# A change to a kernel

A Trainium2 kernel in raw Bass. Each change is traced through the code before it is run; then its result is given, and at the end why.

## The inputs

The reference program's inputs, by name, type and shape:

~~~text
x: float32 [64, 64, 256]
ctx_512: float32 [64, 64, 64]
L0_attn_Wq: float32 [16, 256, 16]
L0_attn_bq: float32 [16, 16]
L0_attn_Wk: float32 [4, 256, 16]
L0_attn_bk: float32 [4, 16]
L0_attn_Wv: float32 [4, 256, 16]
L0_attn_bv: float32 [4, 16]
L0_xattn_Wc: float32 [256, 256]
L0_xattn_bc: float32 [256]
L0_ffn_gate_weight: float32 [64, 256]
L0_ffn_Wg: float32 [64, 176, 256]
L0_ffn_Wu: float32 [64, 176, 256]
L0_ffn_Wd: float32 [64, 256, 176]
L0_ffn_Sg: float32 [352, 256]
L0_ffn_Su: float32 [352, 256]
L0_ffn_Sd: float32 [256, 352]
~~~

## The kernel

This version passes the check below. Parts that the changes do not touch are left out, as marked.

~~~python
import concourse.bass as bass
from concourse import mybir
from contextlib import ExitStack
F32 = mybir.dt.float32
BF16 = mybir.dt.bfloat16
I32 = mybir.dt.int32
U32 = mybir.dt.uint32
ALU = mybir.AluOpType
ACT = mybir.ActivationFunctionType
AX = mybir.AxisListType
B, S, E = 64, 64, 256
H, G, D = 16, 4, 16
NT = B * S // 128
GT = 4
NG = NT // GT
# ... lines 16 to 21 left out
FIRST, LAST = -12, 2 * NT + 10
# ... lines 23 to 35 left out
NB = NT * 128 // BT // 2
# ... lines 37 to 56 left out
class Ring:
    def __init__(self, uses):
        self.uses = uses
        self.at = {name: j for j, (name, _) in enumerate(uses)}
    def bank(self, name):
        return self.at[name] % NR
    def filled(self, name):
        return self.at[name] + 1
    def saved(self, name):
        j = self.at[name]
        who = self.uses[j][1]
        return who, sum(w == who for _, w in self.uses[:j + 1])
    def emptied(self, name):
        j = self.at[name] - NR
        return self.saved(self.uses[j][0]) if j >= 0 else None
# ... lines 72 to 76 left out
    return slice(NE * h, NE * (h + 1))
def weight_rows(g):
    h = 1 - (g - NG) // (NG // 2)
    return slice(NE * h, NE * (h + 1))
def half_blocks(g):
    i = (g - NG) % (NG // 2)
    return slice(GBL * i, GBL * (i + 1))
def half_cols(g):
    i = (g - NG) % (NG // 2)
    return slice(TOK * i, TOK * (i + 1))
def is_self(g):
    return 0 <= g < NG
def is_cross(g):
    return NG <= g < 2 * NG
def crossed(m):
    return NT <= m < 2 * NT
def routed(g):
    return NG <= g < 2 * NG
def ring_uses():
    uses = []
    for m in range(FIRST, LAST):
        if crossed(m - 2):
            uses.append((("OT", m - 2), "act"))
# ... lines 100 to 106 stand in the diff
            if is_self((m + 3) // 4):
                uses.append((("Q1", (m + 3) // 4), "act"))
            if is_cross((m + 3) // 4):
                uses.append((("XT1", (m + 3) // 4), "act"))
            if routed((m - 9) // 4):
                uses.append((("LT", (m - 9) // 4), "dve"))
            if routed((m - 13) // 4):
                uses.append((("WP", (m - 13) // 4), "dve"))
        elif m % 4 == 2:
            if is_self((m + 6) // 4):
                uses.append((("XT1", (m + 6) // 4), "act"))
            if is_self((m + 2) // 4):
                uses.append((("VT", (m + 2) // 4), "act"))
        elif m % 4 == 3:
            if 0 <= (m + 5) // 4 < 2 * NG:
                uses.append((("K", (m + 5) // 4), "act"))
            if routed((m - 7) // 4):
                uses += [(("XN0", (m - 7) // 4), "act"), (("XN1", (m - 7) // 4), "act")]
        else:
            if is_self((m + 4) // 4):
                uses.append((("Q0", (m + 4) // 4), "act"))
            if is_cross((m + 4) // 4):
                uses.append((("XT0", (m + 4) // 4), "act"))
            if routed((m - 8) // 4):
                uses.append((("LP", (m - 8) // 4), "act"))
    return uses
GE = 5
MC = [(0, 128), (128, 128), (256, MS - 256)]
AT = {2 * NT + k: (k,) for k in range(8)} | {2 * NT + 8: (8, 9)}
SAVED = 6
SOON = SAVED + 4
def attention_phase(nc, ctx, mem, w):
    def sem(name):
        return ctx.enter_context(nc.semaphore(f"a_{name}"))
    X, ident, ident_bf, mask, half_pow, zeros = (mem[k] for k in ("X", "ident", "ident_bf", "mask", "half_pow", "zeros"))
# ... lines 142 to 147 stand in the diff
                         "tmp2", "t8", "wa", "rmv", "rst", "rrstd", "rnmr"))
    s_in, s_x0, s_x, s_ctx, n_in, n_x = (w[k] for k in ("s_in", "s_x0", "s_x", "s_ctx", "n_in", "n_x"))
    s_st = sem("ln_stats")
    s_mv = sem("ln_meanvar")
    s_ve = sem("ln_vareps")
    s_pw = sem("ln_power")
    s_rs = sem("ln_rstd")
    s_xh = sem("ln_out")
# ... lines 156 to 161 stand in the diff
    s_vb = sem("values_cross")
    s_sc = sem("scores")
    s_mx = sem("score_max")
    s_sub = sem("score_shift")
    s_exp = sem("exp")
    s_pv = sem("pv")
    s_rc = sem("recip")
    s_att = sem("att")
    s_res = sem("residual")
    s_b = sem("bias_added")
    s_bq = sem("bias_scaled")
    s_zd = sem("dram_zeroed")
    s_c2 = [sem(f"ctx_groups{k}") for k in range(2)]
    s_rst = sem("route_stats")
    s_rmv = sem("route_meanvar")
    s_rve = sem("route_vareps")
    s_rpw = sem("route_power")
    s_rrs = sem("route_rstd")
    s_xn = sem("route_ln_out")
    s_row = [sem(f"rows_stored{k}") for k in range(2)]
    s_wst = [sem(f"weights_stored{k}") for k in range(2)]
    s_kept = sem("kept_scores")
    s_scaled = sem("scaled_scores")
# ... lines 185 to 199 left out
    saver = {"act": s_act, "dve": s_dve}
    ring = Ring(ring_uses())
    KDMA = 16 * H
    def bank(name):
        return banks[ring.bank(name)]
    def saved(name):
        who, count = ring.saved(name)
        return saver[who], count
    def emptied(name):
        who, count = ring.emptied(name)
        return saver[who], count
    with nc.Block() as block:
        @block.sync
        def _(sp):
            def block_keys(g):
                if is_self(g):
                    sp.wait_ge(s_k, g + 1)
                else:
                    sp.wait_ge(*saved(("K", g)))
# ... lines 219 to 229 left out
            def late_inputs():
                sp.dma_start(w["wc_sb"][:], w["wc"].rearrange("(c p) n -> p c n", p=128)).then_inc(s_ctx, 16)
# ... lines 232 to 241 left out
            rows = w["rows"][0:NT * 128, :].rearrange("(g t p) e -> g p t e", p=128, t=GT)
# ... lines 243 to 249 left out
            for g in range(1, NG):
                sp.dma_start(X[:, g * GT:(g + 1) * GT, :], x_rows[:, g * GT:(g + 1) * GT, :]).then_inc(s_x, 16)
            for g in range(2 * NG):
                if g == 1:
                    sp.wait_ge(s_clr, 1)
                if routed(g - 3):
                    store_rows(g - 3)
                if routed(g - 5):
# ... lines 258 to 261 left out
                if g == 1:
                    late_inputs()
                    sp.dma_start(w["rows"][NT * 128:, :], zeros[0:CAP, 0:E + NE]).then_inc(s_zd, 16)
                if 2 <= g <= NG + 1:
                    zero_rows(g - 2)
            for g in range(2 * NG, 2 * NG + 5):
# ... lines 268 to 272 left out
                if routed(g - 3):
                    store_rows(g - 3)
                if routed(g - 5):
# ... lines 276 to 281 left out
        def _(pe):
            def empty_bank(name):
                if ring.emptied(name):
                    pe.wait_ge(*emptied(name))
                return bank(name)
            def xt(g, v):
# ... lines 288 to 293 left out
                last.then_inc(s_fill, 1)
            def project(name, weight, g):
                out = empty_bank(name)
                pe.wait_ge(*saved(("XT1", g)))
                for c in range(2):
                    last = nc.tensor.matmul(out[:], weight(c), xhT[:, g % 2, c, :], start=c == 0, stop=c == 1)
                last.then_inc(s_fill, 1)
            def keys(g):
                if is_self(g):
                    project(("K", g), lambda c: w["wkv_sb"][:, c, :], g)
                else:
# ... lines 305 to 312 left out
                    last.then_inc(s_fill, 1)
            def queries(g, c):
                project((f"Q{c}", g), lambda e: w["wq_sb"][:, e, 128 * c:128 * (c + 1)], g)
            def values_t(g):
                out = empty_bank(("VT", g))
                pe.wait_ge(*saved(("K", g)))
# ... lines 319 to 321 left out
                last.then_inc(s_fill, 1)
            def scores(m):
                g, t = m // GT, m % GT
                cross = is_cross(g)
                if t == 0:
                    pe.wait_ge(s_kbd, KDMA * (g + 1))
                    pe.wait_ge(*saved(("XT1" if cross else "Q1", g)))
                if m >= 2:
                    pe.wait_ge(s_sub, m - 1)
                for c in range(2):
                    if not cross:
# ... lines 333 to 336 left out
                    for r, b in ((0, 0), (1, 0), (0, 1), (1, 1)):
                        rows = slice(64 * r, 64 * (r + 1))
                        at = 128 * t + 64 * b
                        last = nc.tensor.matmul(Sc[m % 2][64 * b:64 * (b + 1), r, 256 * c:256 * (c + 1)],
                                                qT[rows, g % 2, c, at:at + 64],
                                                kbd[g % 2][rows, c, 2 * t + b].rearrange("p h k -> p (h k)"),
                                                start=cross, stop=True)
                last.then_inc(s_sc, 1)
            def probs_t(m):
                pe.wait_ge(s_exp, m + 1)
                for v in range(2):
# ... lines 348 to 351 left out
                    last.then_inc(s_fill, 1)
            def pv(m):
                g, t = m // GT, m % GT
                if t == 0:
                    if is_cross(g):
                        pe.wait_ge(s_vb, 2 * (g - NG + 1))
                    else:
                        pe.wait_ge(*saved(("VT", g)))
                pe.wait_ge(*saved(("TP1", m)))
# ... lines 361 to 370 left out
            def out_t(m):
# ... lines 372 to 376 left out
                last.then_inc(s_fill, 1)
            def wc(m):
                out = empty_bank(("WC", m))
                pe.wait_ge(*saved(("OT", m)))
                for c in range(2):
                    last = nc.tensor.matmul(out[:, 0:E], oT[:, m % 2, c, :], w["wc_sb"][:, c, :],
                                            start=c == 0, stop=c == 1)
                last.then_inc(s_fill, 1)
            def xn_t(g):
                for c in range(2):
# ... lines 387 to 393 left out
                    last.then_inc(s_fill, 1)
            def logits(g):
                out = empty_bank(("LP", g))
                pe.wait_ge(*saved(("XN1", g)))
# ... lines 398 to 400 left out
                last.then_inc(s_fill, 1)
            def logits_t(g):
                out = empty_bank(("LT", g))
                pe.wait_ge(*saved(("LP", g)))
# ... lines 405 to 407 left out
                last.then_inc(s_fill, 1)
            def weights_t(g):
# ... lines 410 to 420 left out
                last.then_inc(s_fill, 1)
            def shared_up(k):
                i, u = k // 6, k % 6
                (m0, n), half = MC[u // 2], u % 2
                if k == 0:
                    pe.wait_ge(s_shw, 48)
                    pe.wait_ge(s_sub, 2 * NT)
                if u == 0:
                    pe.wait_ge(*saved(("XN1", NG + i)))
# ... lines 430 to 437 left out
            for m in range(FIRST, LAST):
                if 0 <= m - 1 < 2 * NT:
                    pv(m - 1)
                if 0 <= m + 1 < 2 * NT:
                    scores(m + 1)
                if crossed(m - 2):
                    out_t(m - 2)
                if 0 <= m < 2 * NT:
                    probs_t(m)
                if crossed(m - 2):
                    wc(m - 2)
                if m % 4 == 1:
# ... lines 450 to 455 left out
                    if routed((m - 9) // 4):
                        logits_t((m - 9) // 4)
                    if routed((m - 13) // 4):
# ... lines 459 to 464 left out
                elif m % 4 == 3:
                    if 0 <= (m + 5) // 4 < 2 * NG:
                        keys((m + 5) // 4)
                    if routed((m - 7) // 4):
                        xn_t((m - 7) // 4)
                else:
# ... lines 471 to 474 left out
                    if routed((m - 8) // 4):
# ... lines 476 to 479 left out
        def _(act):
            def normalize(g, t):
                act.wait_ge(s_rs, g + 1)
                if g >= 1:
                    act.wait_ge(s_fill, ring.filled((f"XT{t // 2}", g - 1)))
                nc.scalar.activation(xh[:, t, :], X[:, GT * (g % NG) + t, :], ACT.Identity,
                                     bias=nmr[:, g % 2, t:t + 1], scale=rstd[:, g % 2, t:t + 1]).then_inc(s_xh, 1)
            def xt(g, v):
                name = (f"XT{v}", g)
                act.wait_ge(s_fill, ring.filled(name))
                src = bank(name)[:].rearrange("p (t c q) -> p c t q", t=2, c=2)
                cols = slice(256 * v, 256 * (v + 1))
                if is_cross(g):
                    if v == 0:
                        act.wait_ge(s_sc, 4 * (g - 1))
                    nc.scalar.activation(qT[:, g % 2, :, cols].rearrange("p c (t q) -> p c t q", t=2), src,
                                         ACT.Identity, scale=SCALE).then_inc(s_act, 1)
                else:
                    nc.scalar.copy(xhT[:, g % 2, :, cols].rearrange("p c (t q) -> p c t q", t=2), src).then_inc(s_act, 1)
            def keys(g):
                name = ("K", g)
                act.wait_ge(s_fill, ring.filled(name))
                if g >= 1:
                    act.wait_ge(s_kbd, KDMA * g)
                src = bank(name)
                if is_cross(g):
                    for t in (0, 1):
                        last = nc.scalar.copy(kT[:].rearrange("p (u t q) -> p u t q", u=2, t=2)[:, :, t, :],
                                              src[64 * t:64 * (t + 1), 0:256].rearrange("p (u q) -> p u q", u=2))
                    last.then_inc(s_act, 1)
                else:
# ... lines 511 to 515 left out
                    nc.scalar.activation(vT[64:128], src.unsqueeze(2).to_broadcast([64, GB, 2, S]),
                                         ACT.Identity, bias=w["bkv_sb"][64:128, :]).then_inc(s_act, 1)
            def queries(g, c):
# ... lines 519 to 521 left out
                act.wait_ge(s_fill, ring.filled(name))
                nc.scalar.activation(qT[:, g % 2, c, :], bank(name)[:], ACT.Identity,
                                     scale=SCALE, bias=w["bqs_sb"][:, c:c + 1]).then_inc(s_act, 1)
            def values(g):
                name = ("VT", g)
                act.wait_ge(s_fill, ring.filled(name))
# ... lines 528 to 531 left out
                for h in range(2):
                    rows = slice(64 * h, 64 * (h + 1))
                    last = nc.scalar.copy(vbd[rows, g % 2, :, :, h, 0:D],
                                          bank(name)[rows, :].rearrange("p (b g d) -> p b g d", g=G, d=D))
                last.then_inc(s_act, 1)
            def out_t(m):
                name = ("OT", m)
                act.wait_ge(s_fill, ring.filled(name))
                nc.scalar.copy(oT[:, m % 2].rearrange("p c q -> p (c q)"), bank(name)[:, 0:E]).then_inc(s_act, 1)
            def probs(m):
                if m >= 2:
                    act.wait_ge(s_pv, m - 1)
                for v in range(2):
                    name = (f"TP{v}", m)
                    act.wait_ge(s_fill, ring.filled(name))
                    nc.scalar.copy(ET[:, m % 2, 4 * v:4 * v + 4].rearrange("p j q -> p (j q)"),
                                   bank(name)[:]).then_inc(s_act, 1)
            def route_norm(g):
                act.wait_ge(s_rrs, g - NG + 1)
                if g >= NG + 2:
                    act.wait_ge(s_row[g % 2], 16 * ((g - NG) // 2))
                    act.wait_ge(s_fill, ring.filled(("XN1", g - 2)))
                else:
                    act.wait_ge(s_fill, ring.filled(("Q1", g - 2 if g - 2 < NG else NG - 1)))
                for t in range(GT):
                    nc.scalar.activation(xhT[:, g % 2, t // 2, 256 * (t % 2):256 * (t % 2 + 1)],
                                         X[:, GT * (g - NG) + t, :], ACT.Identity,
                                         bias=rnmr[:, g % 2, t:t + 1], scale=rrstd[:, g % 2, t:t + 1]).then_inc(s_xn, 1)
            def xn_t(g):
                for c in range(2):
                    name = (f"XN{c}", g)
                    act.wait_ge(s_fill, ring.filled(name))
                    nc.scalar.copy(xnT[:, c, TOK * (g - NG):TOK * (g - NG + 1)], bank(name)[:]).then_inc(s_act, 1)
            def logits(g):
                name = ("LP", g)
                act.wait_ge(s_fill, ring.filled(name))
                if g >= NG + 1:
                    act.wait_ge(s_fill, ring.filled(("LT", g - 1)))
                nc.scalar.copy(logT[:], bank(name)[0:NE, :]).then_inc(s_act, 1)
            def logit_exp(g):
                act.wait_ge(*saved(("LT", g)))
                nc.scalar.activation(lg[:], lg[:], ACT.Exp).then_inc(s_ex, 1)
            def weights_t(g):
# ... lines 575 to 580 stand in the diff
            def first_keys():
                act.wait_ge(s_k, 1)
                for h in range(HH):
                    src = 16 * (2 + h // HQ)
                    act.dma_start(kbd[0][D * h:D * (h + 1), 1, :, h % HQ, :],
                                  kT[src:src + D, :].rearrange("p (b k) -> p b k", k=S)).then_inc(s_kbd, 16)
            def shared_save(k):
                n, half = MC[k // 2][1], k % 2
                act.wait_ge(s_shu, k + 1)
                nc.scalar.copy(mem["su" if half else "sg"][0:n, k // 2, :], mem["banks"][(k + 2) % 4][0:n, :]).then_inc(s_shs, 1)
            act.wait_ge(s_in, n_in)
            nc.scalar.mul(w["bqs_sb"][:], w["bq_sb"][:], SCALE).then_inc(s_bq, 1)
            act.wait_ge(s_bq, 1)
            for m in range(FIRST, LAST):
                if crossed(m - 2):
# ... lines 596 to 601 stand in the diff
                    route_norm((m - 6) // 4)
                if m % 4 == 0 and is_self((m + 8) // 4):
                    normalize((m + 8) // 4, 0)
                    normalize((m + 8) // 4, 1)
                if m % 4 == 1 and is_self((m + 7) // 4):
                    normalize((m + 7) // 4, 2)
                    normalize((m + 7) // 4, 3)
                if m % 4 == 3 and is_cross((m + 5) // 4):
                    normalize((m + 5) // 4, 0)
                    normalize((m + 5) // 4, 1)
                if m % 4 == 0 and is_cross((m + 4) // 4):
                    normalize((m + 4) // 4, 2)
                    normalize((m + 4) // 4, 3)
                if m % 4 == 1:
                    if is_self((m + 7) // 4):
                        xt((m + 7) // 4, 0)
                elif m % 4 == 2:
                    if is_self((m + 6) // 4):
                        xt((m + 6) // 4, 1)
                elif m % 4 == 3:
                    if 0 <= (m + 5) // 4 < 2 * NG:
                        keys((m + 5) // 4)
                if 0 <= m + 1 < 2 * NT:
                    exp(m + 1)
                if m % 4 == 1:
# ... lines 627 to 630 left out
                    if routed((m - 13) // 4):
# ... lines 632 to 635 left out
                elif m % 4 == 3:
                    if routed((m - 7) // 4):
                        xn_t((m - 7) // 4)
                else:
# ... lines 640 to 643 left out
                    if routed((m - 8) // 4):
# ... lines 645 to 649 left out
        def _(dve):
            def stats(g, t):
# ... lines 652 to 657 left out
                nc.vector.bn_stats(st[:, t, :], X[:, GT * (g % NG) + t, :]).then_inc(s_st, 1)
# ... lines 659 to 661 left out
                dve.wait_ge(s_st, 4 * g + t + 1)
                nc.vector.bn_aggr(mv[:, g % 2, t, :], st[:, t, :]).then_inc(s_mv, 1)
            def shift(m):
                dve.wait_ge(s_sc, m + 1)
                sc = Sc[m % 2][:].rearrange("p r (h k) -> p (r h) k", k=S)
                nc.vector.reduce_max(mx[:, m % 2, :], sc, AX.X).then_inc(s_mx, 1)
                if m >= 2:
                    dve.wait_ge(s_fill, ring.filled(("TP1", m - 2)))
                dve.wait_ge(s_mx, m + 1)
                nc.vector.tensor_tensor(E_[:, m % 2, :].rearrange("p (h k) -> p h k", k=S), sc,
                                        mx[:, m % 2, :].unsqueeze(2).to_broadcast([128, H, S]),
                                        ALU.subtract).then_inc(s_sub, 1)
            def recip(m):
                dve.wait_ge(s_pv, m + 1)
                o = O[:, 0:H * VW].rearrange("p (h v) -> p h v", v=VW)
                nc.vector.reciprocal(rc[:, m % 2, :], o[:, :, D]).then_inc(s_rc, 1)
            def output(m):
                o = O[:, 0:H * VW].rearrange("p (h v) -> p h v", v=VW)
                if crossed(m - 2):
                    dve.wait_ge(s_fill, ring.filled(("OT", m - 2)))
                elif m >= 2:
                    dve.wait_ge(s_res, m - 1)
                dve.wait_ge(s_rc, m + 1)
# ... lines 685 to 699 stand in the diff
                if n % GT == 0 and n >= 2 * GT:
                    dve.wait_ge(s_rrs, n // GT - 1)
                dve.wait_ge(s_rst, n + 1)
                nc.vector.bn_aggr(rmv[:, n // GT % 2, n % GT, :], rst[:, n % GT, :]).then_inc(s_rmv, 1)
            def logits(g):
                i, name = g - NG, ("LT", g)
                dve.wait_ge(s_fill, ring.filled(name))
                lt = bank(name)[:, 0:GT * NE].rearrange("p (t e) -> p t e", e=NE)
                nc.vector.reduce_max(m4[:], lt, AX.X).then_inc(s_m4, 1)
                dve.wait_ge(s_m4, i + 1)
                nc.vector.tensor_tensor(lg[:], lt, m4[:].unsqueeze(2).to_broadcast([128, GT, NE]),
                                        ALU.subtract).then_inc(s_dve, 1)
            def groups(g):
                i = g - NG
                dve.wait_ge(s_ex, i + 1)
                if i >= 1:
                    dve.wait_ge(s_scaled, i)
                nc.vector.reduce_sum(r4[:], lg[:], AX.X).then_inc(s_sm, 1)
                nc.vector.reduce_max(gs[:], lg[:].rearrange("p t (g e) -> p (t g) e", e=NE // NGRP),
                                     AX.X).then_inc(s_sm, 1)
                dve.wait_ge(s_sm, 3 * i + 1)
                nc.vector.reciprocal(r4[:], r4[:]).then_inc(s_sm, 1)
                dve.wait_ge(s_sm, 3 * i + 3)
# ... lines 723 to 734 left out
            def experts(g):
# ... lines 736 to 740 left out
                nc.vector.memset(t8[:, :, TOPK:8], -1.0).then_inc(s_t8, 1)
                dve.wait_ge(s_t8, 5 * i + 5)
                for t in range(GT):
                    nc.vector.match_replace(tmp2[:, t, :], t8[:, t, :], tmp[:, t, :], -1.0).then_inc(s_te, 1)
                dve.wait_ge(s_te, 5 * i + 4)
                if i >= 2:
                    dve.wait_ge(s_fill, ring.filled(("WP", g - 2)))
                    dve.wait_ge(s_wst[g % 2], 16 * (i // 2))
                nc.vector.tensor_scalar(wa[:, g % 2, :, key_rows(g)], tmp2[:], 0.0, None, ALU.is_lt).then_inc(s_te, 1)
            def keys(g):
                i, packed = g - NG, bank(("WP", g))[NE:128, 0:GBL]
                blk = mem["keys"][key_rows(g), half_blocks(g)]
                dve.wait_ge(s_packed, i + 1)
                nc.vector.scalar_tensor_tensor(out=blk, in0=packed, scalar=0.0, in1=desc[key_rows(g), half_blocks(g)],
                                               op0=ALU.is_gt, op1=ALU.mult).then_inc(s_blk, 1)
                dve.wait_ge(s_blk, i + 1)
                if i < NG - 1:
                    dve.wait_ge(s_wk, i + 1)
                nc.vector.tensor_tensor(blk, blk, packed, ALU.add).then_inc(s_dve, 1)
            for m in range(FIRST, LAST):
                if 0 <= m - 1 < 2 * NT:
                    recip(m - 1)
# ... lines 763 to 787 stand in the diff
                    groups_kept((m - 11) // 4)
                if m % 4 == 0 and routed((m - 12) // 4):
                    experts((m - 12) // 4)
        @block.gpsimd
        def _(pool):
            def deviation(g):
                pool.wait_ge(s_mv, 4 * (g + 1))
                if g >= 2:
                    pool.wait_ge(s_xh, 4 * (g - 1))
                nc.gpsimd.tensor_scalar(rstd[:, g % 2, :], mv[:, g % 2, :, 1], EPS, None, ALU.add).then_inc(s_ve, 1)
                pool.wait_ge(s_ve, g + 1)
                nc.gpsimd.tensor_tensor(rstd[:, g % 2, :], rstd[:, g % 2, :], half_pow[:, 0:GT],
                                        ALU.pow).then_inc(s_pw, 1)
                pool.wait_ge(s_pw, 2 * g + 1)
                nc.gpsimd.tensor_tensor(nmr[:, g % 2, :], mv[:, g % 2, :, 0], rstd[:, g % 2, :],
                                        ALU.mult).then_inc(s_pw, 1)
                pool.wait_ge(s_pw, 2 * g + 2)
                nc.gpsimd.tensor_scalar(nmr[:, g % 2, :], nmr[:, g % 2, :], -1.0, None, ALU.mult).then_inc(s_rs, 1)
            def route_deviation(g):
                i, k = g - NG, g % 2
                pool.wait_ge(s_rmv, 4 * (i + 1))
                if i >= 2:
                    pool.wait_ge(s_xn, 4 * (i - 1))
                nc.gpsimd.tensor_scalar(rrstd[:, k, :], rmv[:, k, :, 1], EPS, None, ALU.add).then_inc(s_rve, 1)
                pool.wait_ge(s_rve, i + 1)
                nc.gpsimd.tensor_tensor(rrstd[:, k, :], rrstd[:, k, :], half_pow[:, 0:GT], ALU.pow).then_inc(s_rpw, 1)
                pool.wait_ge(s_rpw, 2 * i + 1)
                nc.gpsimd.tensor_tensor(rnmr[:, k, :], rmv[:, k, :, 0], rrstd[:, k, :], ALU.mult).then_inc(s_rpw, 1)
                pool.wait_ge(s_rpw, 2 * i + 2)
                nc.gpsimd.tensor_scalar(rnmr[:, k, :], rnmr[:, k, :], -1.0, None, ALU.mult).then_inc(s_rrs, 1)
# ... lines 818 to 820 left out
                nc.gpsimd.tensor_tensor(tmp[:].rearrange("p t (g e) -> p (t g) e", e=NE // NGRP),
                                        lg[:].rearrange("p t (g e) -> p (t g) e", e=NE // NGRP),
                                        gm[:].unsqueeze(2).to_broadcast([128, GT * NGRP, NE // NGRP]),
                                        ALU.mult).then_inc(s_kept, 1)
                pool.wait_ge(s_kept, i + 1)
                nc.gpsimd.tensor_tensor(sc[:], tmp[:], r4[:].unsqueeze(2).to_broadcast([128, GT, NE]),
                                        ALU.mult).then_inc(s_scaled, 1)
            def weigh(g):
                i = g - NG
                pool.wait_ge(s_scaled, i + 1)
                pool.wait_ge(s_te, 5 * (i + 1))
                if i >= 2:
                    pool.wait_ge(s_wst[g % 2], 16 * (i // 2))
                nc.gpsimd.tensor_tensor(wa[:, g % 2, :, weight_rows(g)], sc[:], wa[:, g % 2, :, key_rows(g)],
                                        ALU.mult).then_inc(s_wa, 1)
            def residual(m):
                pool.wait_ge(s_att, m + 1)
                nc.gpsimd.tensor_tensor(X[:, m, :], X[:, m, :], att[:, m % 2, :], ALU.add).then_inc(s_res, 1)
            def bias(g):
                i = g - NG
                if i == 0:
                    pool.wait_ge(s_ctx, 16 * 3)
                pool.wait_ge(s_xh, 4 * g + 4)
# ... lines 844 to 849 stand in the diff
                pool.wait_ge(s_pv, 4 * (g - 1))
                for h in range(2):
                    nc.gpsimd.tensor_scalar(vbd[:, g % 2, :, :, h, 0:D],
                                            w["ctx2"][:, i % 2].rearrange("p b (g d) -> p b g d", d=D),
                                            mem["halfmask"][:, h:h + 1], None, ALU.mult).then_inc(s_vb, 1)
            nc.gpsimd.memset(kbd[1][:], 0.0).then_inc(s_clr, 1)
            pool.wait_ge(s_clr, 1)
            nc.gpsimd.memset(vbd[:], 0.0).then_inc(s_clr, 1)
            pool.wait_ge(s_clr, 2)
            for h in range(2):
                nc.gpsimd.tensor_scalar(vbd[:, :, :, :, h, D], vbd[:, :, :, :, h, D], mem["halfmask"][:, h:h + 1], None,
                                        ALU.add).then_inc(s_clr, 1)
            def pack_matrix():
                nc.gpsimd.memset(pack[:], 0.0).then_inc(s_pk, 1)
                for i in range(BT):
                    pool.wait_ge(s_pk, i + 1)
                    nc.gpsimd.affine_select(out=pack[:], in_=pack[:], compare_op=ALU.not_equal,
                                            fill=float(2 ** (BT - 1 - i)), base=-i, pattern=[[-BT, 128 // BT]],
                                            channel_multiplier=1).then_inc(s_pk, 1)
            for m in range(FIRST, LAST):
                if m == 8:
                    pack_matrix()
                if m % 4 == 3 and is_self((m + 9) // 4):
                    deviation((m + 9) // 4)
                if m % 4 == 2 and is_cross((m + 6) // 4):
                    deviation((m + 6) // 4)
                if m % 4 == 1 and is_cross((m + 3) // 4):
                    bias((m + 3) // 4)
                if m % 4 == 1 and routed((m - 5) // 4):
                    route_deviation((m - 5) // 4)
                if m % 4 == 2 and is_cross((m + 2) // 4):
                    values((m + 2) // 4)
                if m % 4 == 3 and routed((m - 11) // 4):
                    keep((m - 11) // 4)
                if m % 4 == 0 and routed((m - 12) // 4):
# ... lines 885 to 890 stand in the diff
        out += [("U", g, u) for u in range(6)] + [("D", g, t) for t in range(GT)]
    return out
def moe_phase(nc, ctx, mem, w):
    def sem(name):
        return ctx.enter_context(nc.semaphore(f"m_{name}"))
    X, ident, xnT, key, wt, kw, nz, tk, outs, top1, low, left, cand, off, bits, top2, both, thr, top, tokf, slot, mark, lastk, sg, su, hT, sh, tokens, targets = (
        mem[k] for k in ("X", "ident", "xnT", "keys", "wt", "kw", "nz", "tk", "outs", "top1", "low", "left", "cand", "off", "bits", "top2", "both", "thr", "top", "tokf", "slot",
                         "mark", "lastk", "sg", "su", "hT", "sh", "tokens", "targets"))
    xg, xT, sil, hid, wcol, own, lastone, lastrow = (
        mem[k] for k in ("xg", "xT", "sil", "hid", "wcol", "own", "lastone", "lastrow"))
    lastsb = mem["lastsb"]
    P = mem["banks"]
    sgu, sd, wgu, wd = mem["sgu"], mem["sd"], w["wgu_sb"], w["wd_sb"]
    s_w = w["s_w"]
    y0 = xnT[:].rearrange("p c n -> p (c n)").rearrange("p (g t e) -> p g t e", t=GT, e=E)
    wgu_words = wgu[:].rearrange("p j n -> p (j n)")
    y1 = [wgu_words[:, GT * E * g:GT * E * (g + 1)] for g in range(5)]
    y1 += [tk[:, GT * E * g:GT * E * (g + 1)] for g in range(2)]
    y1 = [y.rearrange("p (t e) -> p t e", e=E) for y in y1] + [sh]
    sums = [y[0:NT * 128, :].rearrange("(g t p) e -> g p t e", p=128, t=GT) for y in w["sums"]]
    out_rows = w["out"].rearrange("(g t p) e -> g p t e", p=128, t=GT)
    XP, GP, DP = P[0:2], P[2:4], P[4:6]
    LATE = late_pieces()
# ... lines 914 to 975 left out
    with nc.Block() as block:
# ... lines 977 to 1111 left out
        def _(act):
            def gate(g):
                for c, (m0, m) in enumerate(MC):
# ... lines 1115 to 1123 left out
                    nc.scalar.copy(su[0:m, c, :], P[2 * c + 1][0:m, :]).then_inc(s_sil, 1)
            def save_down(g):
                for b in range(2):
# ... lines 1127 to 1129 left out
                    nc.scalar.copy(sh[:, 2 * b:2 * b + 2, :].rearrange("p t e -> p (t e)"), P[6 + b][:]).then_inc(s_sh, 1)
# ... lines 1131 to 1140 left out
            def save(e):
# ... lines 1142 to 1144 left out
                nc.scalar.copy(xT[:, e % 2].rearrange("p c s -> p (c s)"), XP[e % 2][:, 0:2 * CAP]).then_inc(s_xe, 1)
# ... lines 1146 to 1164 left out
            for g in range(NG):
                act.wait_ge(s_res, g + 1)
                act.dma_start(out_rows[g], X[:, GT * g:GT * (g + 1), :]).then_inc(s_out, 16)
            act.wait_ge(s_out, 16 * NG)
        @block.gpsimd
        def _(pool):
# ... lines 1171 to 1176 left out
            def add(g):
                pool.wait_ge(s_sh, 2 * (g + 1))
                nc.gpsimd.tensor_tensor(X[:, GT * g:GT * (g + 1), :], X[:, GT * g:GT * (g + 1), :], sh[:],
                                        ALU.add).then_inc(s_add, 1)
            def last_token():
# ... lines 1182 to 1186 left out
                nc.gpsimd.tensor_scalar(base, v, -(UNIT - 1) / 2, ROUND, ALU.add, ALU.add).then_inc(s_bit, 1)
                pool.wait_ge(s_bit, 1)
                nc.gpsimd.tensor_scalar(base, base, -ROUND, None, ALU.add).then_inc(s_bit, 1)
# ... lines 1190 to 1205 left out
                nc.gpsimd.tensor_tensor(off[rows, :], off[rows, :], bits[rows, :], ALU.add).then_inc(s_bit, 1)
# ... lines 1207 to 1213 left out
            def scatter(e):
# ... lines 1215 to 1217 left out
                pool.indirect_dma_start(w["sums"][e % 2],
                                        bass.IndirectOffsetOnAxis(ap=targets[:, e:e + 1], axis=0),
                                        outs[:, e % EB, :], None, compute_op=ALU.add).then_inc(s_s[e % 2], 16)
# ... lines 1221 to 1228 left out
            for m, fill in ((own, 0.0), (lastone, 1.0), (lastrow, float(NT * 128 + CAP - 1))):
# ... lines 1230 to 1234 left out
            nc.gpsimd.tensor_tensor(nz[:], nz[:], key[:], ALU.add).then_inc(s_nz, 1)
            hidden(1)
            last_token()
            nc.gpsimd.iota(tk[:], pattern=[[-UNIT, NT * 64]], base=NT * 128 * UNIT, channel_multiplier=0,
                           allow_small_or_imprecise_dtypes=True).then_inc(s_tk, 1)
            add(0)
            hidden(2)
            add(1)
            for g in range(3, GE):
                hidden(g)
                add(g - 1)
# ... lines 1246 to 1248 left out
            add(GE - 1)
# ... lines 1250 to 1257 left out
            for g in range(NG):
                pool.wait_ge(s_y[g], 32)
                nc.gpsimd.tensor_tensor(y0[:, g], y0[:, g], y1[g], ALU.add).then_inc(s_sum, 1)
        @block.vector
        def _(dve):
            def late_drain(k):
# ... lines 1264 to 1270 left out
                elif kind == "D":
                    x = X[:, GT * g + n, :]
                    dve.wait_ge(s_late, k + 1)
                    nc.vector.tensor_tensor(x, out[:, 0:E], x, ALU.add).then_inc(s_ladd, 1)
            def weights(e):
                j = e % EB
                dve.wait_ge(s_g[j], 16 * (e // EB + 1))
                nc.vector.tensor_scalar(wcol[:, j:j + 1], xg[:, j, E + e:E + e + 1], own[:], lastone[:],
                                        ALU.mult, ALU.add).then_inc(s_wc, 1)
# ... lines 1280 to 1304 left out
            nc.vector.tensor_reduce(lastk[:, 3:4], nz[:], AX.X, ALU.min).then_inc(s_min, 1)
            dve.wait_ge(s_top1, rounds)
            nc.vector.tensor_scalar(low[:], top1[:], -(UNIT - 1) / 2, ROUND, ALU.add, ALU.add).then_inc(s_unp, 1)
            dve.wait_ge(s_unp, 1)
            nc.vector.tensor_scalar(low[:], low[:], -ROUND, None, ALU.add).then_inc(s_unp, 1)
# ... lines 1310 to 1316 left out
            for i in range(BT):
# ... lines 1318 to 1321 left out
                nc.vector.scalar_tensor_tensor(out=left[:], in0=cand[:, i, :], scalar=-bit, in1=left[:],
                                               op0=ALU.mult, op1=ALU.add).then_inc(s_unp, 1)
# ... lines 1324 to 1346 left out
            nc.vector.tensor_scalar(thr[0:NE, :], top[NE:128, CAP - 2:CAP - 1], float(UNIT * NT * 64), None,
                                    ALU.add).then_inc(s_thr, 1)
            dve.wait_ge(s_bit, 8 + 2 * BT)
            nc.vector.tensor_reduce(lastk[NE:128, 2:3], off[NE:128, :], AX.X, ALU.max).then_inc(s_tok, 1)
            nc.vector.tensor_scalar(mark[NE:128, :], top[NE:128, :], 0.0, None, ALU.is_equal).then_inc(s_tok, 1)
            dve.wait_ge(s_tok, 1)
            nc.vector.tensor_scalar(lastk[NE:128, 5:6], lastk[NE:128, 2:3], float(-UNIT * NT * 128),
# ... lines 1354 to 1358 left out
            nc.vector.tensor_tensor(lastk[NE:128, 2:3], lastk[NE:128, 2:3], lastk[NE:128, 5:6],
                                    ALU.add).then_inc(s_tok, 1)
            dve.wait_ge(s_tok, 4)
            nc.vector.scalar_tensor_tensor(out=mark[NE:128, :], in0=top[NE:128, :], scalar=-1.0,
                                           in1=mark[NE:128, :], op0=ALU.mult, op1=ALU.add).then_inc(s_tok, 1)
            dve.wait_ge(s_tok, 6)
            nc.vector.tensor_scalar(tokf[NE:128, 0:CAP - 1], mark[NE:128, 0:CAP - 1], 1.0 / UNIT, float(NT * 128),
                                    ALU.mult, ALU.add)
            nc.vector.tensor_scalar(tokf[NE:128, CAP - 1:CAP], lastk[NE:128, 2:3], 1.0 / UNIT, float(NT * 128),
                                    ALU.mult, ALU.add).then_inc(s_tok, 1)
# ... lines 1369 to 1371 left out
            nc.vector.tensor_scalar(targets[:], P[0][0:CAP, 0:NE], own[:], lastrow[:], ALU.mult,
                                    ALU.add).then_inc(s_list, 1)
# ... lines 1374 to 1388 left out
            def overflow(b):
                dve.wait_ge(s_ov, b + 1)
                xt = X[:, 2 * b:2 * b + 2, :]
                nc.vector.tensor_tensor(xt, P[b % 8][:].rearrange("p (t e) -> p t e", e=E), xt, ALU.add).then_inc(s_xo, 1)
# ... lines 1393 to 1396 left out
            for g in range(NG):
                dve.wait_ge(s_sum, g + 1)
                dve.wait_ge(s_xo, 2 * g + 2)
                x = X[:, GT * g:GT * (g + 1), :]
                nc.vector.tensor_tensor(x, x, y0[:, g], ALU.add).then_inc(s_res, 1)
def decoder_layer(nc, x, ctx_rows, wq, bq, wk, bk, wv, bv, wc, bc, gate, sgu, sd, wgu, wd, out):
    ctx = ExitStack()
    with ctx:
        def sb(name, shape, dt=F32):
            return stack[-1].enter_context(nc.sbuf_tensor(name, shape, dt))
# ... lines 1407 to 1409 left out
        rows_d = nc.dram_tensor("rows_d", (NT * 128 + CAP, E + NE), F32, kind="Internal").ap()
        sums_d = [nc.dram_tensor(f"sum{k}_d", (NT * 128 + CAP, E), F32, kind="Internal").ap() for k in range(2)]
        lasts_d = nc.dram_tensor("lasts_d", (NE, E), F32, kind="Internal").ap()
        mem = {}
        mem["X"] = sb("X", [128, NT, E])
# ... lines 1415 to 1419 left out
        w = dict(gate=gate, x=x, ctx=ctx_rows, wq=wq, bq=bq, wk=wk, bk=bk, wv=wv, bv=bv, wc=wc, bc=bc, rows=rows_d,
                 sums=sums_d, lasts=lasts_d, wgu=wgu, wd=wd, sgu=sgu, sd=sd, out=out)
        mem["keys"] = sb("keys", [128, NB])
        mem["wt"] = sb("wt", [128, NT * 64])
        early = ExitStack()
        stack.append(early)
        mem["xnT"] = sb("xnT", [128, 2, NT * 128])
# ... lines 1427 to 1434 left out
        mem["ring"] = [pb(f"ring{k}", [128, 512]) for k in range(NR)]
        mem["banks"] = [mem["Sc"][k // 2][:, k % 2] for k in range(4)] + [mem["O"][:]] + [r[:] for r in mem["ring"]]
        attn = ExitStack()
        stack.append(attn)
        for name, shape in (("gate", [128, 2, NE]), ("desc", [128, NB]), ("pack", [128, 128 // BT]), ("logT", [NE, TOK]), ("lg", [128, GT, NE]),
                            ("m4", [128, GT]), ("r4", [128, GT]), ("sc", [128, GT, NE]), ("gs", [128, GT * NGRP]),
                            ("gs2", [128, GT * NGRP]), ("g8", [128, GT, 8]), ("gm", [128, GT * NGRP]),
                            ("tmp", [128, GT, NE]), ("tmp2", [128, GT, NE]), ("t8", [128, GT, 8]),
                            ("wa", [128, 2, GT, 2 * NE]), ("rmv", [128, 2, GT, 2]), ("rst", [128, GT, 6]),
                            ("rrstd", [128, 2, GT]), ("rnmr", [128, 2, GT])):
            mem[name] = sb(name, shape)
        mem["zeros"] = zeros = sb("zeros", [128, E + NE])
        mem["ident_bf"] = sb("ident_bf", [128, 128], BF16)
        mem["mask"] = sb("mask", [128, HQ * S], BF16)
        mem["halfmask"] = sb("halfmask", [128, 2])
        mem["amv"] = sb("amv", [128, 2, GT, 2])
        mem["ast"] = sb("ast", [128, GT, 6])
        mem["arstd"] = sb("arstd", [128, 2, GT])
        mem["nmr"] = sb("nmr", [128, 2, GT])
        mem["xh"] = sb("xh", [128, GT, E])
        mem["xhT"] = sb("xhT", [128, 2, 2, TOK])
        mem["qT"] = sb("qT", [128, 2, 2, TOK])
        mem["kT"] = sb("kT", [64, TOK])
        mem["vT"] = sb("vT", [128, GB, 2, S])
        mem["vbd"] = sb("vbd", [128, 2, GB, G, 2, VW])
        mem["ET"] = sb("ET", [128, 2, H // 2, 128])
        mem["E"] = sb("E", [128, 2, H * S])
        mem["mx"] = sb("mx", [128, 2, H])
# ... lines 1463 to 1468 stand in the diff
        w["bq_sb"] = sb("bq_sb", [128, 2])
        w["bqs_sb"] = sb("bqs_sb", [128, 2])
        w["bkv_sb"] = sb("bkv_sb", [128, 1])
        w["bc_sb"] = sb("bc_sb", [128, E])
        w["ctxA"] = sb("ctxA", [128, 2, GT, G * D])
        w["ctx2"] = sb("ctx2", [128, 2, GB, G * D])
        s_const = ctx.enter_context(nc.semaphore("constants"))
        s_zero = ctx.enter_context(nc.semaphore("const_fill"))
        s_vconst = ctx.enter_context(nc.semaphore("constants_dve"))
        w["s_in"] = ctx.enter_context(nc.semaphore("inputs"))
        w["s_x0"] = ctx.enter_context(nc.semaphore("x_first"))
        w["s_x"] = ctx.enter_context(nc.semaphore("x_rest"))
        w["s_ctx"] = ctx.enter_context(nc.semaphore("ctx"))
        w["n_in"], w["n_x"] = 16 * 6, 16 * (NG - 1)
        with nc.Block() as block:
            @block.gpsimd
            def _(pool):
                for n, (m, value) in enumerate(((mem["ident"], 0.0), (mem["mask"], 0.0))):
                    nc.gpsimd.memset(m[:], value).then_inc(s_zero, 1)
                pool.wait_ge(s_zero, 2)
                nc.gpsimd.affine_select(out=mem["ident"][:], in_=mem["ident"][:], compare_op=ALU.not_equal, fill=1.0,
                                        base=0, pattern=[[-1, 128]], channel_multiplier=1).then_inc(s_const, 1)
# ... lines 1491 to 1498 left out
                for h in range(2):
                    pool.wait_ge(s_const, 4 + h)
                    nc.gpsimd.iota(mem["desc"][NE * h:NE * (h + 1), :], pattern=[[-BT * UNIT, NB]],
                                   base=(NT * 128 - BT * NB * h) * UNIT, channel_multiplier=0,
# ... lines 1503 to 1513 left out
            def _(sp):
                x_rows = x.rearrange("(n p) e -> p n e", p=128)
                sp.dma_start(mem["X"][:, 0:GT, :], x_rows[:, 0:GT, :]).then_inc(w["s_x0"], 16)
# ... lines 1517 to 1531 left out
        stack.append(moe)
        for name, shape in (("kw", [128, NB]), ("nz", [128, NB]), ("tk", [128, NT * 64]), ("outs", [CAP, EB, E]), ("top1", [128, CAP]),
# ... lines 1534 to 1543 left out
def kernel(**inputs):
# ... lines 1545 to 1551 left out
    arrays = {
# ... lines 1553 to 1560 left out
        "wc": a["xattn_Wc"].T,
# ... lines 1562 to 1577 left out
~~~

## The check

Each version is built for the chip and then run in the instruction-level simulator with its race detector on. The run must end, and the outputs must be finite and agree with the reference within bounds. A version can fail by a data race, a semaphore race, a deadlock, NaN or inf, wrong values, a read of memory that it has not written, or a refusal by the build. The simulator fills memory that was never written with NaN and refuses most reads of bytes that still belong to an earlier tile.

## Change 1, to the kernel above

~~~diff
--- before.py
+++ after.py
@@ -100,7 +100,7 @@
         if 0 <= m < 2 * NT:
             uses += [(("TP0", m), "act"), (("TP1", m), "act")]
         if crossed(m - 2):
-            uses.append((("WC", m - 2), "dve"))
+            uses.append((("WC", m - 2), "act"))
         if m % 4 == 1:
             if is_self((m + 7) // 4):
                 uses.append((("XT0", (m + 7) // 4), "act"))
@@ -142,6 +142,7 @@
     xh, xhT, qT, kT, kbd, vT, vbd, ET, E_, mx, mv, st, rstd, nmr, rc, att, oT = (
         mem[k] for k in ("xh", "xhT", "qT", "kT", "kbd", "vT", "vbd", "ET", "E", "mx", "amv", "ast", "arstd", "nmr",
                          "rc", "att", "oT"))
+    wcs = mem["wcs"]
     Sc, O, banks = mem["Sc"], mem["O"], mem["ring"]
     xnT, gate, desc, pack, logT, lg, m4, r4, sc, gs, gs2, g8, gm, tmp, tmp2, t8, wa, rmv, rst, rrstd, rnmr = (
         mem[k] for k in ("xnT", "gate", "desc", "pack", "logT", "lg", "m4", "r4", "sc", "gs", "gs2", "g8", "gm", "tmp",
@@ -156,6 +157,7 @@
     s_fill = sem("ring_filled")
     s_act = sem("ring_act")
     s_dve = sem("ring_dve")
+    s_cross = sem("cross_added")
     s_k = sem("keys_saved")
     s_kbd = sem("keys_blocked")
     s_clr = sem("cleared")
@@ -575,6 +577,12 @@
                 name = ("WP", g)
                 act.wait_ge(s_fill, ring.filled(name))
                 nc.scalar.copy(mem["wt"][weight_rows(g), half_cols(g)], bank(name)[0:NE, :]).then_inc(s_wk, 1)
+            def cross(m):
+                name = ("WC", m)
+                act.wait_ge(s_fill, ring.filled(name))
+                if m - NT >= 2:
+                    act.wait_ge(s_cross, m - NT - 1)
+                nc.scalar.copy(wcs[:, m % 2, :], bank(name)[:, 0:E]).then_inc(s_act, 1)
             def exp(m):
                 act.wait_ge(s_sub, m + 1)
                 nc.scalar.activation(E_[:, m % 2, :], E_[:, m % 2, :], ACT.Exp).then_inc(s_exp, 1)
@@ -596,6 +604,8 @@
                     out_t(m - 2)
                 if 0 <= m < 2 * NT:
                     probs(m)
+                if crossed(m - 2):
+                    cross(m - 2)
                 if m % 4 == 2 and routed((m - 10) // 4):
                     logit_exp((m - 10) // 4)
                 if m % 4 == 2 and routed((m - 6) // 4):
@@ -685,15 +695,9 @@
                 nc.vector.tensor_tensor(att[:, m % 2, :].rearrange("p (h d) -> p h d", d=D), o[:, :, 0:D],
                                         rc[:, m % 2, :].unsqueeze(2).to_broadcast([128, H, D]),
                                         ALU.mult).then_inc(s_att, 1)
-            def wc(m):
-                name = ("WC", m)
-                dve.wait_ge(s_fill, ring.filled(name))
-                if m % GT == 0:
-                    dve.wait_ge(s_b, m // GT - NG + 1)
-                nc.vector.tensor_tensor(X[:, m - NT, :], bank(name)[:, 0:E], X[:, m - NT, :], ALU.add).then_inc(s_dve, 1)
             def route_stats(m):
                 n = m - NT
-                dve.wait_ge(s_dve, ring.saved(("WC", m))[1])
+                dve.wait_ge(s_cross, n + 1)
                 nc.vector.bn_stats(rst[:, n % GT, :], X[:, n, :]).then_inc(s_rst, 1)
             def route_meanvar(m):
                 n = m - NT
@@ -763,25 +767,23 @@
                     output(m - 1)
                 if 0 <= m + 1 < 2 * NT:
                     shift(m + 1)
+                if crossed(m - 3):
+                    route_stats(m - 3)
                 gp, gx, t = (m + 12) // 4, (m + 9) // 4, m % 4
                 if is_self(gp):
                     stats(gp, t)
                 if is_cross(gx):
                     stats(gx, (m + 1) % 4)
-                if crossed(m - 2):
-                    wc(m - 2)
                 if is_self(gp):
                     meanvar(gp, t)
                 if is_cross(gx):
                     meanvar(gx, (m + 1) % 4)
-                if crossed(m - 2):
-                    route_stats(m - 2)
                 if m % 4 == 1 and routed((m - 9) // 4):
                     logits((m - 9) // 4)
                 if m % 4 == 1 and routed((m - 13) // 4):
                     keys((m - 13) // 4)
-                if crossed(m - 2):
-                    route_meanvar(m - 2)
+                if crossed(m - 3):
+                    route_meanvar(m - 3)
                 if m % 4 == 2 and routed((m - 10) // 4):
                     groups((m - 10) // 4)
                 if m % 4 == 3 and routed((m - 11) // 4):
@@ -844,6 +846,12 @@
                 nc.gpsimd.tensor_tensor(X[:, GT * i:GT * (i + 1), :], X[:, GT * i:GT * (i + 1), :],
                                         w["bc_sb"][:].unsqueeze(1).to_broadcast([128, GT, E]),
                                         ALU.add).then_inc(s_b, 1)
+            def cross(m):
+                if m % GT == 0:
+                    pool.wait_ge(s_b, m // GT - NG + 1)
+                pool.wait_ge(*saved(("WC", m)))
+                nc.gpsimd.tensor_tensor(X[:, m - NT, :], wcs[:, m % 2, :], X[:, m - NT, :],
+                                        ALU.add).then_inc(s_cross, 1)
             def values(g):
                 i = g - NG
                 pool.wait_ge(s_c2[i % 2], 48 * (i // 2 + 1))
@@ -885,6 +893,8 @@
                     weigh((m - 12) // 4)
                 if 0 <= m - 1 < NT:
                     residual(m - 1)
+                if crossed(m - 2):
+                    cross(m - 2)
 def late_pieces():
     out = []
     for g in range(GE, NG):
@@ -1463,6 +1473,7 @@
         mem["rc"] = sb("rc", [128, 2, H])
         mem["att"] = sb("att", [128, 2, E])
         mem["oT"] = sb("oT", [128, 2, 2, 128])
+        mem["wcs"] = sb("wcs", [128, 2, E])
         w["wq_sb"] = sb("wq_sb", [128, 2, E])
         w["wkv_sb"] = sb("wkv_sb", [128, 2, 2 * G * D])
         w["wc_sb"] = sb("wc_sb", [128, 2, E])
~~~

### Trace

**Step 1. The hunks, in order.**
- `ring_uses`: the owner of `("WC", m - 2)` goes from `"dve"` to `"act"`. This touches the `s_act` and `s_dve` counts, not the bank order.
- `wcs = mem["wcs"]`: a new name.
- `s_cross`: a new semaphore.
- ACT `cross(m)`: copies a ring bank into `wcs[:, m % 2, :]` and increments `s_act`.
- ACT loop: `cross(m - 2)` after `probs(m)`.
- DVE: `wc` is removed; `route_stats` waits on `s_cross` instead of `s_dve`.
- DVE loop: `route_stats` and `route_meanvar` go from `m - 2` to `m - 3`, and `route_stats` moves up.
- Pool `cross(m)`: adds `wcs` into `X` and increments `s_cross`.
- Pool loop: `cross(m - 2)` is the last item of the iteration.
- Allocation: `wcs` is [128, 2, E] float32, 2 KiB per partition.

The constants are NT = 64·64/128 = 32, NG = 8, FIRST = -12, LAST = 74.

**Step 2. Do the ring counts still match the order of increments?**
`saved` counts the uses of one owner up to index j, so ACT must increment `s_act` in ring order. At m = 34 the ring lists OT 32, TP0 34, TP1 34, WC 32. ACT runs `out_t(32)`, `probs(34)` (two increments), then `cross(32)`, and only afterwards the rest.

At m = 37 the order is OT 35, TP0 37, TP1 37, WC 35, then XT0, Q1 or XT1. ACT's `cross(35)` comes before the `xt((m + 7) // 4, 0)` branch. The printed orders agree.

DVE keeps LT and WP as its only ring owners; `logits` and `keys` increment `s_dve` in that order. The count for LT falls with the removed increments, since it derives from the list.

**Step 3. Does the ACT copy wait on something that comes later?**
PE at m issues `out_t(m-2)`, `probs_t(m)`, `wc(m-2)`. ACT at m saves OT, then TP0 and TP1, then WC: the same order. `empty_bank(("WC", m))` needs an earlier ring entry emptied, and up to iteration m = 63 the entries just before it are OT, TP0 and TP1, saved by ACT ahead of `cross`. No cycle lies between PE and ACT alone.

The further wait is `act.wait_ge(s_cross, m - NT - 1)` for tiles n ≥ 2. For n = 2 it asks 1, Pool's add of n = 0, which read slot 0. That protects the slot that is rewritten, and makes ACT depend on Pool.

**Step 4. Are the new operands legal and their bytes written first?**
ACT reads PSUM and writes SBUF. Pool reads `wcs` and `X` in SBUF and never touches PSUM, which the Trainium skill's PSUM page forbids it. Pool's read is behind `pool.wait_ge(*saved(("WC", m)))`, so the `wcs` half has been written.

The removed `wc` carried `dve.wait_ge(s_b, m // GT - NG + 1)`. The Pool version carries the same wait on `m % GT == 0`, so `bias` on that group of X is complete before the add. The growth is 2 KiB, and the total cannot be formed from the printed lines.

**Step 5. Which path leads from the add to the statistics?**
DVE `route_stats(m)` has `dve.wait_ge(s_cross, n + 1)` and increments `s_rst`. `route_meanvar` has `dve.wait_ge(s_rst, n + 1)` and increments `s_rmv` once per tile.

For n = 3 (tile 35), DVE reaches both at m = 38, through `crossed(m - 3)`. `route_stats(35)` waits for `s_cross` ≥ 4, which means Pool has finished `cross(32)` to `cross(35)`. The only printed increment of `s_cross` is the one in Pool's `cross`.

**Step 6. Where do Pool's four adds stand in its own stream?**
Pool runs `cross(m - 2)` at the bottom of iteration m: tile 32 at m = 34, tile 33 at 35, tile 34 at 36, tile 35 at 37. After m = 36, `s_cross` can reach 3.

The question is what Pool must pass at m = 37 before its bottom. 37 % 4 is 1, so `if m % 4 == 1 and is_cross((m + 3) // 4)` gives g = 10 and runs `bias(10)`. Its printed wait, `pool.wait_ge(s_xh, 4 * g + 4)`, asks for the normalizes of group 10, issued by ACT at m = 35 and m = 36, before ACT's m = 37.

Next comes `if m % 4 == 1 and routed((m - 5) // 4)`: (37 - 5) // 4 = 8 = NG, so `route_deviation(8)` runs. With i = 0, its first line is `pool.wait_ge(s_rmv, 4 * (i + 1))`, that is, `s_rmv` ≥ 4.

**Step 7. Can that wait ever be met?**
`s_rmv` = 4 needs `route_meanvar(35)`, hence `s_rst` ≥ 4, hence `route_stats(35)`, hence `s_cross` ≥ 4. The fourth increment is `cross(35)`, which Pool issues after `residual` at the end of the same m = 37. Pool is held above it at `route_deviation(8)`.

The chain is therefore: Pool's wait for `s_rmv` ≥ 4 → DVE's `route_meanvar(35)` → DVE's wait for `s_cross` ≥ 4 → Pool's `cross(35)`, later in the same instruction stream. The skill's overview gives each engine its own instruction stream and program counter, so a blocked wait holds everything behind it. This is a closed cycle.

It does not turn on a race in timing: `s_rmv` stops at 3 on every schedule. In the old text DVE made the add itself at m = 37 and ran `route_meanvar(35)` in the same iteration, with nothing from Pool later than `bias` in the path.

**Step 8. Could a left-out line break the cycle?**
The Pool loop's relevant part is printed, apart from the few lines shown by the diff, and the definitions of `route_deviation`, `route_stats` and `cross` are printed in full. The rest of `route_meanvar` is printed too. Another increment of `s_rmv` or `s_cross` would have to hide elsewhere; nothing printed suggests one.

The other engines then pile up. ACT's `cross(37)` asks `s_cross` ≥ 4 at m = 39, and ACT's `route_norm(8)` asks `s_rrs` ≥ 1 at m = 38. Neither is satisfied.

**Step 9. Does something else fail before m = 37 on Pool?**
Tiles 32 to 34 take the path ACT copy, Pool add, DVE stats, with a semaphore on each edge: `s_act`, `s_cross`. The write to `wcs` slot 0 for tile 34 is behind `s_cross` ≥ 1. Reads of X group 0 by ACT's `normalize` are finished before `bias`, through `s_xh`. No unordered access shows in those iterations.

**Step 10. Weighing.**
The cycle in steps 6 and 7 is certain on every schedule, and is met in the first routed group. A build refusal over space is only a remote possibility with 2 KiB added. The forecast is that the run stops with Pool at `route_deviation(8)`, waiting for a fourth `s_rmv` that depends on its own later `cross(35)`.

Verdict before the run: it deadlocks (chance of passing: 2 in 100).

### Result

The version deadlocked.

~~~text
DeadlockException: Deadlock detected!
simulate(): machine quiescent with 15 timeline(s) still parked — deadlock:
  Core 0: DVE waits for PL, PL waits for DVE.
  Core 0: DVE is stuck at I-5939 (BNStats, kernel.py:701): a_cross_added (Sem116) is 3 and must be >= 4. PL I-6940 (TensorTensor, kernel.py:853) would add 1, but comes 4 instructions after I-6932, where PL is stuck; 28 more instructions would ad
~~~

## Trying a fix

Step 7 found this: DVE at `BNStats` reads `a_cross_added` 3 where `route_stats(35)` needs 4; PL's add I-6940 is `cross(35)`, behind I-6932 in `route_deviation(8)`. The message is cut after this pair. `cross(m - 2)` must precede `route_deviation` in Pool's iteration.

~~~diff
--- before.py
+++ after.py
@@ -884,4 +884,6 @@
                 if m % 4 == 1 and is_cross((m + 3) // 4):
                     bias((m + 3) // 4)
+                if crossed(m - 2):
+                    cross(m - 2)
                 if m % 4 == 1 and routed((m - 5) // 4):
                     route_deviation((m - 5) // 4)
@@ -894,6 +896,4 @@
                 if 0 <= m - 1 < NT:
                     residual(m - 1)
-                if crossed(m - 2):
-                    cross(m - 2)
 def late_pieces():
     out = []
~~~

At m = 37 Pool now issues `cross(35)` before waiting for `s_rmv`; DVE can then finish `route_meanvar(35)` at m = 38, ahead of anything needing ACT's `route_norm(8)`. Later groups repeat this with the same spacing. `bias` still precedes the adds, and no count or allocation changes. The remaining risk is a wait in a left-out line or a race that the early stop hid; both look unlikely. Chance of passing: 87 in 100.

The patched version passed the check.

The pass confirms that Pool gets past `route_deviation(8)` and that the run ends with right values; it was not run on a chip. The patch cures the fault and keeps the change whole. In Pool's stream `route_deviation`, `values`, `keep` and `weigh` now stand behind the same iteration's add. "`cross(m - 2)` must precede `route_deviation` in Pool's iteration" is too strong: issuing `route_deviation` one iteration later would, by the printed waits, also break the cycle.

## Why change 1 failed

The rule is that a wait may not rest on an instruction behind it in its own stream, even through another engine; a blocked wait holds what follows. The skill's overview page gives each engine its own stream, synchronised only through semaphores. What protected these lines before was that Pool's early wait depended on no later Pool instruction. A chip would therefore hang too (not run).

The trace in hindsight. Steps 6 and 7 decided it, with the right tiles, iterations and values. One side remark is false. Step 7, "which Pool issues after `residual`": at m = 37 the guard `0 <= m - 1 < NT` is 36 < 32, so no residual is issued. The cycle does not rest on it. Whether the added 2 KiB fit, which steps 4 and 10 left open, is settled: the failing version was built and ran until it deadlocked, and the patched version, with the same allocations, passed.

To carry over. When an instruction moves to another engine's stream, check every wait ahead of it in that stream for a chain, through any other engines, back to that instruction; here `route_deviation` needed statistics of the very tile that Pool added below it.
